# A change to a kernel

A Trainium2 kernel in raw Bass. Each change is traced through the code before it is run; then its result is given, and at the end why.

## The inputs

From the reference program:

~~~python
kernel_name = 'mk_pixart_seq_d4_seqx_r8_9d4382'
~~~

The reference program's inputs, by name, type and shape:

~~~text
x: float32 [16, 56, 128]
cond_1024: float32 [16, 128]
ctx_1024: float32 [16, 1500, 128]
L0_xcond_ln_gamma: float32 [128]
L0_xcond_ln_beta: float32 [128]
L0_xcond_Wq: float32 [128, 128]
L0_xcond_Wk: float32 [128, 128]
L0_xcond_Wv: float32 [128, 128]
L0_xcond_router_W: float32 [384, 3]
L0_xcond_router_b: float32 [3]
L0_xcond_e_w1: float32 [3, 384, 256]
L0_xcond_e_b1: float32 [3, 256]
L0_xcond_e_w2: float32 [3, 256, 128]
L0_xcond_e_b2: float32 [3, 128]
L0_xcond_gate_w1: float32 [384, 128]
L0_xcond_gate_b1: float32 [128]
L0_xcond_gate_w2: float32 [128, 128]
L0_xcond_gate_b2: float32 [128]
L0_xcond_out_w: float32 [128, 128]
L0_xcond_out_b: float32 [128]
L1_xcond_Wq: float32 [128, 128]
L1_xcond_bq: float32 [128]
L1_xcond_Wkv: float32 [128, 256]
L1_xcond_bkv: float32 [256]
L1_xcond_Wp: float32 [128, 128]
L1_xcond_bp: float32 [128]
L1_xcond_Wss_q: float32 [128, 256]
L1_xcond_bss_q: float32 [256]
L1_xcond_Wss_kv: float32 [128, 256]
L1_xcond_bss_kv: float32 [256]
L2_xcond_W_mod: float32 [128, 768]
L2_xcond_b_mod: float32 [768]
L2_xcond_W_qkv: float32 [128, 384]
L2_xcond_b_qkv: float32 [384]
L2_xcond_W_proj: float32 [128, 128]
L2_xcond_b_proj: float32 [128]
L2_xcond_W_qc: float32 [128, 128]
L2_xcond_b_qc: float32 [128]
L2_xcond_W_kvc: float32 [128, 256]
L2_xcond_b_kvc: float32 [256]
L2_xcond_W_cproj: float32 [128, 128]
L2_xcond_b_cproj: float32 [128]
L2_xcond_W_mlp1: float32 [128, 512]
L2_xcond_b_mlp1: float32 [512]
L2_xcond_W_mlp2: float32 [512, 128]
L2_xcond_b_mlp2: float32 [128]
L3_xcond_ln1_g: float32 [128]
L3_xcond_ln1_b: float32 [128]
L3_xcond_aff1_w: float32 [128, 256]
L3_xcond_aff1_b: float32 [256]
L3_xcond_ln2_g: float32 [128]
L3_xcond_ln2_b: float32 [128]
L3_xcond_aff2_w: float32 [128, 256]
L3_xcond_aff2_b: float32 [256]
L3_xcond_sa_qw: float32 [128, 128]
L3_xcond_sa_qb: float32 [128]
L3_xcond_sa_kw: float32 [128, 128]
L3_xcond_sa_kb: float32 [128]
L3_xcond_sa_vw: float32 [128, 128]
L3_xcond_sa_vb: float32 [128]
L3_xcond_sa_ow: float32 [128, 128]
L3_xcond_sa_ob: float32 [128]
L3_xcond_ca_qw: float32 [128, 128]
L3_xcond_ca_qb: float32 [128]
L3_xcond_ca_kw: float32 [128, 128]
L3_xcond_ca_kb: float32 [128]
L3_xcond_ca_vw: float32 [128, 128]
L3_xcond_ca_vb: float32 [128]
L3_xcond_ca_ow: float32 [128, 128]
L3_xcond_ca_ob: float32 [128]
L3_xcond_ffn_w1: float32 [128, 512]
L3_xcond_ffn_b1: float32 [512]
L3_xcond_ffn_w2: float32 [512, 128]
L3_xcond_ffn_b2: float32 [128]
~~~

## The kernel

This version passes the check below. Parts that the changes do not touch are left out, as marked.

~~~python
from collections import namedtuple
from contextlib import ExitStack
import concourse.bass as bass
from concourse import mybir
F32 = mybir.dt.float32
F16 = mybir.dt.float16
ALU = mybir.AluOpType
ACT = mybir.ActivationFunctionType
AX = mybir.AxisListType
B, T, D = 16, 56, 128
S = 1500
C = 12
KC = S // C
NT = 3
TC = C // NT
TK = S // NT
NH, DH = 16, 8
# ... lines 18 to 20 left out
PW = 2 * T
NP = NH // 2
R = B * T
HR = R // 2
RT = R // PW
E = 3
DFF = 4 * D
QUAD = 4
ROWS = 2 + 3 * 2 * DH
VW = 2 * DH + 2
RING = 4
UNITS = NP * NT
SC_RING = 3
MX_BANK, MX_RING = 3, 3
PV_BANK = 6
MISC_BANK = 7
# ... lines 37 to 42 stand in the diff
SLOT_MISC = {0: (True, 8), 1: (False, 0), 2: (False, 1), 3: (False, 2), 4: (False, 3), 6: (False, 4),
             8: (False, 5), 9: (False, 6), 10: (False, 7)}
MAXES = [2, 2, 2, 2, 2, 2, 2, 3, 2, 3, 2, 0]
JOIN_BANK = MX_BANK + 1
CHAIN_MISC = {5: 3, 7: 4}
# ... lines 48 to 52 left out
STACKED = 16 * 2
# ... lines 54 to 79 left out
NORM = [("mean",), ("var",), ("spread",)]
def norm(k):
    return [(kind[0], k) for kind in NORM]
HIDDEN = [("hid", j) for j in range(DFF // D)]
QK = [("q", 0), ("k", 0)]
CHAINS = {
    ("entry", 1): norm(1) + [("cq", 0)],
    ("cross", 1): [("out", 0)] + norm(2) + QK,
    ("self", 2): [("out", 0)] + norm(3) + [("cq", 0)],
    ("cross", 2): [("out", 0)] + norm(4) + HIDDEN + [("ffn", 0)] + norm(5) + QK,
    ("self", 3): [("out", 0), ("cq", 0)],
    ("cross", 3): [("out", 0)] + norm(6) + HIDDEN + [("ffn", 0), ("rows", 0)],
}
MODULATION = {1: (Q_SCALE, Q_SHIFT), 2: (SCALE_A, SHIFT_A), 3: None, 4: (SCALE_M, SHIFT_M), 5: (GAMMA_1, BETA_1),
# ... lines 94 to 102 stand in the diff
    for stage, layer, u in CHAIN_ORDER:
        chain, was = [], None
        for kind, arg in CHAINS[stage, layer]:
            fed = None
            if kind in ("var", "ffn"):
                fed = counted("step_fed_act")
            elif kind in ("spread", "q") or kind == "out" or (kind, arg) == ("hid", 0) or (kind, layer) == ("cq", 1):
# ... lines 110 to 122 stand in the diff
        for n, step in enumerate(chain):
            plan[first + n // 2, CHAIN_SLOTS[n % 2]] = step
# ... lines 125 to 131 stand in the diff
    for b in range(B - 2):
# ... lines 133 to 143 stand in the diff
        def sem(name):
            if name not in sems:
                sems[name] = stack.enter_context(nc.semaphore(name))
            return sems[name]
        def sb(name, shape, dt=F32):
            return stack.enter_context(nc.sbuf_tensor(name, shape, dt))
        PS = stack.enter_context(nc.psum_tensor("PS", [128, 8, 512], F32))
        W = {}
        first_cols = sum(w[name].shape[1] for name in FIRST_WEIGHTS)
        first_w = sb("first_w", [128, first_cols])
        at = 0
        for name in FIRST_WEIGHTS:
            W[name] = first_w[:, at:at + w[name].shape[1]].unsqueeze(1)
            at += w[name].shape[1]
        for name in WEIGHTS:
            if name not in FIRST_WEIGHTS:
                rows, cols = w[name].shape
# ... lines 161 to 163 left out
        place, nv = {}, 0
# ... lines 165 to 174 left out
        std8 = sb("std8", [PW, 2, RT // 2])
        rstd8 = sb("rstd8", [PW, 2, RT // 2])
# ... lines 177 to 190 left out
        eps = sb("eps", [128, 2])
# ... lines 192 to 199 left out
        A = [A_first[:, k, :] for k in range(4)] + [sb(f"A{i}", [128, R]) for i in range(4, 10)]
        CEN, SQ, XH = A[0], A[1], A[3]
        OALL = sb("OALL", [128, R])
# ... lines 203 to 221 left out
        q_all = sb("q_all", [128, QUAD, B, PW], F16)
        q_st = sb("q_st", [128, 2, QUAD, PW], F16)
        q_mx = sb("q_mx", [128, 2, QUAD, PW], F16)
# ... lines 225 to 231 left out
        orec = sb("orec", [128, 2 * T])
# ... lines 233 to 245 left out
        xn_b = A[1][:, 2 * T:6 * T].rearrange("p (a j t) -> p a j t", a=2, j=2)
        v2_b = A[0][0:PW, 0:4 * D].rearrange("p (a s d) -> p a s d", a=2, s=2)
# ... lines 248 to 254 left out
        def ge(eng, name, value=1):
            if not (isinstance(value, int) and value <= 0):
                eng.wait_ge(sem(name), value)
# ... lines 258 to 262 left out
        def ahead(misc, steps, bank):
            for b, k in steps:
                misc((b, 0, b), k, bank)
# ... lines 266 to 273 left out
        def pipeline(first, body):
            def at(b):
                return (b, b // 2, b % 2) if b < B else None
            first()
            for b in range(B):
                body(at(b), at(b + 1), at(b + 2), at(b + 3))
        def ge_ahead(eng, *waits):
            values = [(name, v if isinstance(v, int) else eng.snap(v)) for name, v in waits]
# ... lines 282 to 284 left out
        def ge_known(eng, *waits):
            values = [(name, v if isinstance(v, int) else eng.to_reg(v)) for name, v in waits]
            eng.wait_ge(sem("ident_done"), 1)
            for name, v in values:
                ge(eng, name, v)
        def rows_of(t, b):
            return t[:, bass.ds(b * T, T)]
        def pair(k):
# ... lines 293 to 298 stand in the diff
            return t.rearrange("p (b t) -> p b t", b=HB)
        def hspread(k, u):
            return mod[:, k, HB * u:HB * u + HB].unsqueeze(2).to_broadcast([128, HB, T])
        def by_batch(t):
            return t[:, :].rearrange("p (b t) -> p b t", b=B)
        def spread(k):
            return mod[:, k, :].unsqueeze(2).to_broadcast([128, B, T])
        block = stack.enter_context(nc.Block())
        def cross_of(layer):
            if layer == 1:
                return dict(n=0, norm=0, mod=True, kw=W["L1_xcond_Wkv"][:, 0, 0:D], vw=W["L1_xcond_Wkv"][:, 0, D:2 * D],
# ... lines 310 to 326 left out
        SELF = {
# ... lines 328 to 334 left out
        FFN = {
# ... lines 336 to 339 left out
        LNS = [("x_in", 0), ("x0", 0), ("x1", 1), ("x2_self", 1), ("x2_cross", 1), ("x2", 0), ("x3_cross", 0)]
# ... lines 341 to 348 left out
        def _(sp):
            sp.dma_start(xrows[:, :, :], x.rearrange("b t d -> (b t) d").rearrange("(k p) d -> p k d", p=PW))\
              .then_inc(sem("x_loaded"), 16)
            sp.dma_start(cond_sb[:, :], cond).then_inc(sem("cond_loaded"), 16)
# ... lines 353 to 359 left out
            for layer in range(layers):
                n0 = B * (layer - 1)
                def fetch(dst, b, signal):
                    rows = ctx[bass.ds(b, 1)].rearrange("o (p c) d -> (o p) c d", p=KC)
# ... lines 364 to 421 left out
                def q_stack(u, rows=(0, 1)):
                    lo, hi = HB * u, HB * u + HB
                    sp.wait_ge(sem("q_out"), WRITTEN * (2 * (layer - 1) + u + 1))
                    for a in rows:
                        sp.dma_start(q_all[64 * a + 2:64 * a + ROWS, :, lo:hi, :].rearrange("p k b n -> p k (b n)"),
                                     q_dram[QUAD * a:QUAD * a + QUAD, :, :, lo:hi, :]
                                     .rearrange("k d j b n -> (d j) k (b n)")).then_inc(sem("q_stacked"), 16)
                def q_ready(u):
                    sp.wait_ge(sem("q_stacked"), STACKED * (2 * (layer - 1) + u + 1))
# ... lines 431 to 437 left out
                def q_max(batch):
                    ge(sp, "max_ready", UNITS * (n0 + batch[0] - 1))
                    q_for(batch, q_mx, "q_mx_loaded")
# ... lines 441 to 446 left out
                def first():
                    load((0, 0, 0))
                    load((1, 0, 1))
                    keys_first(0)
                    if layer == 1:
# ... lines 452 to 462 stand in the diff
                    q_max((1, 0, 1))
                def attend(batch, following, behind, third):
                    b, i, p = batch
                    if following:
# ... lines 467 to 471 left out
                    if behind:
                        q_max(behind)
# ... lines 474 to 488 left out
            sp.wait_ge(sem("stored"), 32)
        @block.gpsimd
        def _(pool):
            pool.memset(ident[:, :], 0.0).then_inc(sem("ident_zero"), 1)
            pool.memset(mean_w[:, :], 1.0 / D).then_inc(sem("consts"), 1)
            pool.memset(to_dims[:, :, :], 0.0).then_inc(sem("consts"), 1)
            pool.memset(eps[:, 0:1], 1e-5).then_inc(sem("consts"), 1)
            pool.memset(eps[:, 1:2], 1e-6).then_inc(sem("consts"), 1)
# ... lines 497 to 505 left out
            pool.memset(q_all[:, :, :, :], 0.0).then_inc(sem("consts"), 1)
            pool.wait_ge(sem("consts"), 8)
            def qk_copy(batch):
# ... lines 509 to 511 left out
                pool.tensor_copy(qk_b[:, p, :], rows_of(A[5], b)).then_inc(sem("qk_copied"), 1)
# ... lines 513 to 550 left out
            def cross_copies(layer, rest):
                cr = cross_of(layer)
# ... lines 553 to 590 left out
                def first():
# ... lines 592 to 612 left out
        def _(act):
# ... lines 614 to 616 left out
            def norm_steps(k):
# ... lines 618 to 620 left out
                for u in range(2):
                    act.wait_ge(sem("ln_var"), 2 * k + u + 1)
                    act.activation(std8[:, u, :], PS[0:PW, 4 + u, 0:RT // 2], ACT.Sqrt,
                                   bias=eps[0:PW, LNS[k][1]:LNS[k][1] + 1]).then_inc(sem("ln_std"), 1)
            norm_steps(0)
            act.wait_ge(sem("turned"), 1)
            for u in range(2):
                act.wait_ge(sem("ln_done"), u + 1)
                act.activation(halves(A[4])[:, u, :], halves(XH)[:, u, :], ACT.Identity, scale=col("L0_xcond_ln_gamma"),
                               bias=col("L0_xcond_ln_beta")).then_inc(sem("nx_done"), 1)
# ... lines 631 to 645 left out
            def l0_exp(batch):
                b, i, p, r = batch
                act.wait_ge(sem("neg0_done"), b + 1)
                act.activation(p0[:, p, :].rearrange("q (t k) -> q t k", t=NT), PS[0:T, 3 * p:3 * p + 3, 0:TK], ACT.Exp,
                               bias=neg0[:, p:p + 1], accum_out=sum0[:, p:p + 1]).then_inc(sem("p0_done"), 1)
# ... lines 651 to 671 left out
            def preparation(layer):
                cr = cross_of(layer)
                n0 = B * cr["n"]
                def misc(batch, k, bank=MISC_BANK):
                    b, i, p = batch
                    n = n0 + b
                    kind, t = MISC[k]
                    if kind == "T":
                        act.wait_ge(sem("cxT_ready"), NT * n + t + 1)
                        dst = cxT[:, TK * t:TK * t + TK]
                        if cr["mod"]:
                            if t == 0:
                                act.wait_ge(sem("mod_copied"), b + 1)
                            act.activation(dst, PS[:, bank, 0:TK], ACT.Identity, scale=mod_b[:, p, 0:1],
                                           bias=mod_b[:, p, 1:2]).then_inc(sem("cxT_done"), 1)
                        else:
                            act.activation(dst, PS[:, bank, 0:TK], ACT.Copy).then_inc(sem("cxT_done"), 1)
                    elif kind == "K":
                        act.wait_ge(sem("k_ready"), NT * n + t + 1)
                        ge(act, "k_lo_done", NT * (n - 2) + t + 1)
                        act.activation(k_full[:, p, TK * t:TK * t + TK], PS[:, bank, 0:TK], ACT.Identity, bias=cr["kb"])\
                           .then_inc(sem("k_full_done"), 1)
                    else:
                        act.wait_ge(sem("v_ready"), NT * n + t + 1)
                        act.activation(v_sb[:, p, TC * t:TC * t + TC, :, 0:2 * DH],
                                       PS[0:KC, bank, :].rearrange("p (c r d) -> p c r d", c=TC, r=NP), ACT.Copy)\
                           .then_inc(sem("v_done"), 1)
# ... lines 699 to 705 left out
            for e in range(E):
                act.wait_ge(sem("router_shifted"), e + 1)
                act.activation(A[e][:, :], A[e][:, :], ACT.Exp).then_inc(sem("router_exp"), 1)
            misc1 = preparation(1)
            for k in range(2 * E + 1):
                bias = col("L0_xcond_e_b1", k) if k < 2 * E else col("L0_xcond_gate_b1")
                if layers > 1:
                    ahead(misc1, AHEAD[3 * k:3 * k + 1], DENSE_BANK)
# ... lines 714 to 716 left out
                act.activation(halves(A[7]), pair(1 + k % 2), ACT.Identity, bias=bias).then_inc(sem("hid_z"), 1)
                act.activation(halves(A[8]), pair(1 + k % 2), ACT.Tanh, bias=half[:, k:k + 1], scale=0.5)\
                   .then_inc(sem("hid_tanh"), 1)
                if layers > 1:
                    ahead(misc1, AHEAD[3 * k + 1:3 * k + 3], DENSE_BANK)
            act.wait_ge(sem("gate_ready"), 1)
            act.activation(halves(A[7]), pair(0), ACT.Tanh, bias=half[:, 7:8], scale=0.25).then_inc(sem("gate_tanh"), 1)
# ... lines 724 to 731 stand in the diff
                       .then_inc(sem("step_done_act"), 1)
            def work_on(step):
                if step.kind == "mean":
                    act.wait_ge(sem(step.done[0]), step.done[1])
                    act.activation(sq_h, cen_h, ACT.Square).then_inc(sem("step_fed_act"), 1)
# ... lines 737 to 742 stand in the diff
                ge(act, "q_out", WRITTEN * n)
                ge(act, "dve_consts", DVE_CONSTS)
                act.activation(qh[:, :, h, :], hbatch(cq_h), ACT.Copy, scale=mask[:, h:h + 1]).then_inc(sem("q_high"), 1)
            def cross(layer):
                cr = cross_of(layer)
                n0 = B * cr["n"]
                misc = preparation(layer)
                plan = CROSS_PLAN[layer]
                def shift_rows(batch):
                    b, i, p = batch
                    act.wait_ge(sem(f"q_loaded{p}"), 16 * (B // 2 * cr["n"] + i + 1))
                    act.wait_ge(sem("shift_ready"), n0 + b + 1)
                    act.activation(q_st[64:66, p, :, :], PS[64:66, MX_BANK, 0:QUAD * PW].rearrange("p (k n) -> p k n", k=QUAD),
                                   ACT.Copy).then_inc(sem("shift_done1"), 1)
                def attend(batch, following, behind, _):
                    b, i, p = batch
                    for c in range(C):
# ... lines 760 to 766 left out
                        for u in range(2):
                            act.wait_ge(sem("scores_ready"), 2 * n + u + 1)
                            act.activation(probs[:, c % RING, u * HR:(u + 1) * HR],
                                           PS[0:KC, (2 * c + u) % SC_RING, 0:HR], ACT.Exp).then_inc(sem("exp_done"), 1)
# ... lines 771 to 779 left out
            def self_attention(layer):
                s = SELF[layer][0]
                misc = preparation(layer)
                def exponentials(batch):
# ... lines 784 to 786 left out
                    act.activation(s_sh[p], s_sh[p], ACT.Exp).then_inc(sem("ss_exp"), 1)
                def back(batch):
                    b, i, p = batch
                    n = B * s + b
                    act.wait_ge(sem("spT_ready"), n + 1)
                    ge(act, "spv_ready", n)
# ... lines 793 to 801 stand in the diff
                def both(b, n):
# ... lines 803 to 809 stand in the diff
                    beside(b, 2)
# ... lines 811 to 819 stand in the diff
                cross(1)
            if layers > 2:
                self_attention(2)
                cross(2)
            if layers > 3:
                self_attention(3)
                cross(3)
                whole("cross", 3, 1)
        @block.tensor
        def _(pe):
            mm = pe.matmul
            def linear(dst, weights, rows, signal):
                for u in range(2):
                    for k, (wt, r) in enumerate(zip(weights, rows)):
# ... lines 834 to 842 left out
            def norm_steps(k):
# ... lines 844 to 846 left out
                for u in range(2):
                    mm(pair(0)[:, u, :], mean_w[:, :], halves(X)[:, u, :], start=True, stop=True).then_inc(sem("ln_mean"), 1)
# ... lines 849 to 867 left out
            pe.transpose(PS[:, 7, 0:D], W["L0_xcond_Wk"][:, 0, :], ident[:, :]).then_inc(sem("wkT_ready"), 1)
# ... lines 869 to 943 left out
            def preparation(layer):
                cr = cross_of(layer)
                n0 = B * cr["n"]
                def misc(batch, k, bank=MISC_BANK, behind_step=None):
                    b, i, p = batch
                    n = n0 + b
                    kind, t = MISC[k]
                    if behind_step:
                        pe.wait_ge(sem(behind_step.done[0]), behind_step.done[1])
                    if k == 0:
                        ge(pe, "v_done", NT * n)
                    else:
                        was, wt = MISC[k - 1]
                        if was == "K":
                            pe.wait_ge(sem("k_full_done"), NT * n + wt + 1)
                        else:
                            ge(pe, {"T": "cxT_done", "V": "v_done"}[was], NT * n + wt + 1)
                    if kind == "T":
                        if t == 0:
                            if cr["norm"] is None:
                                pe.wait_ge(sem(f"cx_loaded{p}"), LOADED * (B // 2 * cr["n"] + i + 1))
                            else:
                                pe.wait_ge(sem("cx_normed"), n + 1)
                        for c in range(TC):
                            last = pe.transpose(PS[:, bank, c * KC:(c + 1) * KC], cx[:, p, TC * t + c, :],
                                                ident[0:KC, 0:KC])
                        last.then_inc(sem("cxT_ready"), 1)
                    elif kind == "K":
                        pe.wait_ge(sem("cxT_done"), NT * n + t + 1)
                        mm(PS[:, bank, 0:TK], cr["kw"], cxT[:, TK * t:TK * t + TK], start=True, stop=True)\
                            .then_inc(sem("k_ready"), 1)
                    else:
                        pe.wait_ge(sem("cxT_done"), NT * n + t + 1)
                        for c in range(TC):
                            k0 = (TC * t + c) * KC
                            last = mm(PS[0:KC, bank, c * D:(c + 1) * D], cxT[:, k0:k0 + KC], cr["vw"],
                                      start=True, stop=True)
                        last.then_inc(sem("v_ready"), 1)
# ... lines 982 to 993 left out
            for k in range(2 * E + 1):
# ... lines 995 to 1001 left out
                if k < 2 * E:
                    wts = [w1[:, k // 2, j, (k % 2) * D:(k % 2 + 1) * D] for j in range(3)]
                else:
                    wts = [W["L0_xcond_gate_w1"][:, j, :] for j in range(3)]
# ... lines 1006 to 1023 left out
            def evacuated(layer, batch, k):
                kind, t = MISC[k]
                return {"T": "cxT_done", "K": "k_full_done", "V": "v_done"}[kind], NT * (B * (layer - 1) + batch[0]) + t + 1
            def multiply(step, bank):
                kind, layer, u = step.kind, step.layer, step.u
                f = FFN.get(layer)
                dst = PS[:, bank, 0:HR]
                chain = STEPS[step.stage, layer, u]
                k = chain.index(step)
                if k:
                    pe.wait_ge(sem(chain[k - 1].done[0]), chain[k - 1].done[1])
                if step.fed:
                    pe.wait_ge(sem(step.fed[0]), step.fed[1])
                if step.stage == "entry" and kind == "mean":
                    ge(pe, "x0")
                if kind == "out":
                    wt = cross_of(layer)["ow"] if step.stage == "cross" else SELF[layer][3]
                    last = mm(dst, wt, hcols(A[5], u), start=True, stop=True)
                elif kind == "mean":
                    last = mm(dst, mean_w[:, :], hcols(X, u), start=True, stop=True)
                elif kind == "var":
                    for j in range(RT // 2):
                        last = mm(PS[0:PW, bank, j:j + 1], sq_h[:, j * PW:(j + 1) * PW], mean_w[:, 0:1], start=True, stop=True)
                elif kind == "spread":
                    for j in range(RT // 2):
                        last = mm(PS[:, bank, j * PW:(j + 1) * PW], rstd8[:, u, j:j + 1].to_broadcast([PW, 128]),
                                  ident[0:PW, 0:PW], start=True, stop=True)
                elif kind == "hid":
                    last = mm(dst, W[f[0]][:, 0, step.arg * D:(step.arg + 1) * D], hcols(A[4], u), start=True, stop=True)
                elif kind == "ffn":
                    for j in range(4):
                        last = mm(dst, W[f[2]][:, j, :], hid_h[j], start=(j == 0), stop=(j == 3))
                elif kind == "q":
                    last = mm(dst, SELF[layer + 1][1][0], hcols(A[4], u), start=True, stop=True)
                elif kind == "k":
                    last = mm(dst, SELF[layer + 1][1][1], hcols(A[4], u), start=True, stop=True)
                elif kind == "cq":
                    last = mm(dst, CROSS_Q[layer][0], cq_input(layer, u), start=True, stop=True)
                else:
                    for j in range(RT // 2):
                        last = pe.transpose(PS[0:PW, bank, j * D:(j + 1) * D],
                                            X[:, u * HR + j * PW:u * HR + (j + 1) * PW], ident[:, :])
                last.then_inc(sem("step_ready"), 1)
            def cross(layer):
                cr = cross_of(layer)
                n0 = B * cr["n"]
                plan = CROSS_PLAN[layer]
                if layer > 1:
                    pe.wait_ge(sem("so_out"), B * (layer - 1))
# ... lines 1073 to 1077 left out
                misc = preparation(layer)
                def unit(batch, u, joined=None):
                    b, i, p = batch
                    n = n0 + b
                    if joined is not None and u == 1:
# ... lines 1083 to 1095 stand in the diff
                    b, i, p = batch
                    pe.wait_ge(sem("split_done"), n0 + b + 1)
                    pe.wait_ge(sem("max_done"), UNITS * (n0 + b + 1))
                    for r in range(NP):
                        a, k = r // QUAD, r % QUAD
                        last = mm(PS[64 * a:64 * a + 2, MX_BANK, k * PW:k * PW + PW], msplit[:, r, :],
# ... lines 1102 to 1126 left out
                def scores(batch, c):
                    b, i, p = batch
                    n = C * (n0 + b) + c
                    if c == 0:
                        pe.wait_ge(sem(f"q_loaded{p}"), 16 * (B // 2 * cr["n"] + i + 1))
# ... lines 1132 to 1141 left out
                def first():
# ... lines 1143 to 1145 left out
                def beside(batch, c, behind):
                    step = plan.get((batch[0], c))
                    if step:
                        before = CHAIN_MISC[c]
# ... lines 1150 to 1177 left out
                pipeline(first, attend)
            def self_attention(layer):
                s, wts, _, ow, _ = SELF[layer]
                misc = preparation(layer)
                def turn(batch):
                    b, i, p = batch
                    if b == 0:
                        pe.wait_ge(sem("attn_out"), PAIRS * (layer - 1))
                    ge_ahead(pe, ("ss_exp", B * s + b + 1))
                    for rb in range(NP):
                        last = pe.transpose(PS[0:PW, 4, rb * T:(rb + 1) * T],
                                            s_sh[p][:, 2 * rb:2 * rb + 2, :].rearrange("p h t -> p (h t)"), ident[0:T, 0:T])
                    last.then_inc(sem("spT_ready"), 1)
                def front(batch, before=None):
# ... lines 1192 to 1228 stand in the diff
                    values(b)
                    beside(b, 1)
                    beside(b, 2)
                def back(b):
                    turn(b)
                    ge(pe, "so_out", B * s + b[0])
                    values(b)
# ... lines 1236 to 1242 stand in the diff
            if layers > 2:
                self_attention(2)
                cross(2)
            if layers > 3:
                self_attention(3)
                cross(3)
                pe.wait_ge(sem("attn_out"), 3 * PAIRS)
                whole("cross", 3, 1)
        @block.vector
        def _(dve):
            chain = [0]
            def then(instruction):
                chain[0] += 1
                instruction.then_inc(sem("dve_chain"), 1)
                dve.wait_ge(sem("dve_chain"), chain[0])
            dve.wait_ge(sem("xT_ready"), 1)
            dve.tensor_copy(halves(X), pair(0)).then_inc(sem("x_in"), 1)
            def norm_steps(k):
# ... lines 1261 to 1264 left out
                for u in range(2):
                    dve.wait_ge(sem("ln_std"), 2 * k + u + 1)
                    dve.reciprocal(rstd8[:, u, :], std8[:, u, :]).then_inc(sem("ln_rstd"), 1)
# ... lines 1268 to 1277 left out
            dve.tensor_copy(wkT[:, :], PS[:, 7, 0:D]).then_inc(sem("turned"), 1)
            def modulate(dst, scale, shift, signal, k):
                dve.wait_ge(sem("ln_done"), 2 * (k + 1))
                then(dve.tensor_tensor(by_batch(dst), by_batch(XH), spread(scale), ALU.mult))
                dve.tensor_tensor(by_batch(dst), by_batch(dst), spread(shift), ALU.add).then_inc(sem(signal), 1)
# ... lines 1283 to 1286 left out
            dve.tensor_scalar(siluT[:, :], siluT[:, :], 0.5, None, ALU.mult).then_inc(sem("silu_done"), 1)
# ... lines 1288 to 1414 left out
            for k in range(2 * E + 1):
# ... lines 1416 to 1419 left out
                dve.scalar_tensor_tensor(out=(OALL, A[3])[k % 2][:, :], in0=A[8][:, :], scalar=1.0, in1=A[7][:, :],
                                         op0=ALU.add, op1=ALU.mult).then_inc(sem("hid_done"), 1)
                if k == 1:
                    router_probs()
                if k >= 2 and k % 2 == 0:
# ... lines 1425 to 1428 left out
                    if e == 0:
                        dve.tensor_tensor(A[6][:, :], A[6][:, :], A[0][:, :], ALU.mult).then_inc(sem("expert_done"), 1)
                    else:
                        then(dve.tensor_tensor(A[9][:, :], A[9][:, :], A[e][:, :], ALU.mult))
                        dve.tensor_tensor(A[6][:, :], A[6][:, :], A[9][:, :], ALU.add).then_inc(sem("expert_done"), 1)
# ... lines 1434 to 1439 left out
            dve.scalar_tensor_tensor(out=X[:, :], in0=A[8][:, :], scalar=0.5, in1=X[:, :],
                                     op0=ALU.mult, op1=ALU.add).then_inc(sem("x0"), 1)
            dve.wait_ge(sem("x0"), 1)
            def feed(step):
                layer, u = step.layer, step.u
                if step.stage == "cross":
                    dve.wait_ge(sem("attn_out"), PAIRS * (layer - 1) + PAIRS // 2 * (u + 1))
                    bias = cross_of(layer)["vb"]
                else:
                    dve.wait_ge(sem("so_out"), B * (layer - 2) + HB * (u + 1))
                    bias = SELF[layer][2][2]
                dve.tensor_scalar(hcols(A[5], u), hcols(OALL, u), bias, None, ALU.add).then_inc(sem("step_fed"), 1)
            def evacuate(step, bank):
                kind, layer, u = step.kind, step.layer, step.u
                src, xs = PS[:, bank, 0:HR], hcols(X, u)
# ... lines 1455 to 1462 stand in the diff
                    if kind == "out":
                        bias = cross_of(layer)["ob"] if step.stage == "cross" else SELF[layer][4]
                    else:
                        bias = col(FFN[layer][3])
                    gate = {("self", "out"): GATE_A, ("cross", "ffn"): GATE_M}.get((step.stage, kind)) if layer == 2 else None
                    if gate is None:
                        dve.scalar_tensor_tensor(out=xs, in0=src, scalar=bias, in1=xs, op0=ALU.add, op1=ALU.add)\
                           .then_inc(sem("step_done"), 1)
                    else:
                        dve.tensor_scalar(xh_h, src, bias, None, ALU.add).then_inc(sem("step_done"), 1)
                        dve.wait_ge(sem("step_done"), step.done[1])
                        then(dve.tensor_tensor(hbatch(xh_h), hbatch(xh_h), hspread(gate, u), ALU.mult))
                        dve.tensor_tensor(xs, xs, xh_h, ALU.add).then_inc(sem("step_fed"), 1)
                elif kind == "mean":
                    dve.tensor_tensor(cen_h, xs, src, ALU.subtract).then_inc(sem("step_done"), 1)
                elif kind == "spread":
                    dve.tensor_tensor(xh_h, cen_h, src, ALU.mult).then_inc(sem("step_done"), 1)
                    if MODULATION[step.arg]:
                        scale, shift = MODULATION[step.arg]
                        dst = hbatch(hcols(A[4], u))
                        dve.wait_ge(sem("step_done"), step.done[1])
                        then(dve.tensor_tensor(dst, hbatch(xh_h), hspread(scale, u), ALU.mult))
                        dve.tensor_tensor(dst, dst, hspread(shift, u), ALU.add).then_inc(sem("step_fed"), 1)
                elif kind == "q":
                    dve.tensor_scalar(hcols(A[5], u), src, SELF[layer + 1][2][0], QSCALE, ALU.add, ALU.mult)\
                       .then_inc(sem("step_done"), 1)
                elif kind == "k":
                    dve.tensor_scalar(hcols(A[6], u), src, SELF[layer + 1][2][1], None, ALU.add).then_inc(sem("step_done"), 1)
                elif kind == "cq":
                    dve.tensor_scalar(cq_h, src, CROSS_Q[layer][1], QSCALE, ALU.add, ALU.mult).then_inc(sem("step_done"), 1)
                else:
                    dve.tensor_copy(out_rows[u], PS[0:PW, bank, :].rearrange("p (k d) -> p k d", d=D))\
                       .then_inc(sem("step_done"), 1)
# ... lines 1496 to 1503 left out
            def cross(layer):
                cr = cross_of(layer)
                n0 = B * cr["n"]
                plan = CROSS_PLAN[layer]
# ... lines 1508 to 1529 left out
                def finish(batch):
# ... lines 1531 to 1537 left out
                    dve.scalar_tensor_tensor(out=acc[:, :, p, :], in0=pv[:, :, 1, :], scalar=head_mask[:, 1:2],
                                             in1=acc[:, :, p, :], op0=ALU.mult, op1=ALU.add).then_inc(sem("attn_read"), 1)
                def divide(i):
                    n = PAIRS * cr["n"] + i
                    dve.wait_ge(sem("pair_ready"), n + 1)
                    dve.reciprocal(orec[:, :], PS[:, JOIN_BANK, PW:2 * PW]).then_inc(sem("orec_done"), 1)
# ... lines 1544 to 1546 left out
                def first():
# ... lines 1548 to 1578 left out
                        divide(PAIRS - 1)
                pipeline(first, attend)
            def self_attention(layer):
                s, _, bs, _, ob = SELF[layer]
                def front(batch):
# ... lines 1584 to 1590 stand in the diff
                    ge(dve, "ss_shifted", n)
                    mx_u = s_mx[:, :].rearrange("p (u h) -> p u h", u=2)
                    dve.tensor_reduce(mx_u, sc, AX.X, ALU.max).then_inc(sem("ss_max"), 1)
                    ge(dve, "spT_ready", n - 1)
                    dve.wait_ge(sem("ss_max"), n + 1)
                    dve.tensor_tensor(s_sh[p].rearrange("p (u h) t -> p u h t", u=2), sc,
                                      mx_u.unsqueeze(3).to_broadcast([T, 2, NP, T]), ALU.subtract)\
                       .then_inc(sem("ss_shifted"), 1)
                def back(batch):
# ... lines 1600 to 1621 stand in the diff
                batches(front, both, back)
            def whole(stage, layer, u):
# ... lines 1624 to 1630 stand in the diff
                cross(1)
            if layers > 2:
                self_attention(2)
                cross(2)
            if layers > 3:
                self_attention(3)
                cross(3)
                whole("cross", 3, 1)
# ... lines 1639 to 1653 left out
~~~

## The check

Each version is built for the chip and then run in the instruction-level simulator with its race detector on. The run must end, and the outputs must be finite and agree with the reference within bounds. A version can fail by a data race, a semaphore race, a deadlock, NaN or inf, wrong values, a read of memory that it has not written, or a refusal by the build. The simulator fills memory that was never written with NaN and refuses most reads of bytes that still belong to an earlier tile.

## Change 1, to the kernel above

~~~diff
--- before.py
+++ after.py
@@ -37,6 +37,7 @@
 MISC = [("T", 0), ("T", 1), ("T", 2), ("K", 0), ("K", 1), ("K", 2), ("V", 0), ("V", 1), ("V", 2)]
 AHEAD = [(0, k) for k in range(9)] + [(1, k) for k in range(8)]
 DENSE_BANK, SELF_BANK = 0, 5
+CHAIN_BANK, SV_BANK, SELF_PV = 7, 6, D
 CX_ROWS = ((0, 112), (112, KC))
 LOADED = 16 * len(CX_ROWS)
 HB = B // 2
@@ -94,9 +95,9 @@
               6: (GAMMA_2, BETA_2)}
 CHAIN_ORDER = [("entry", 1, 0), ("entry", 1, 1), ("cross", 1, 0), ("cross", 1, 1), ("self", 2, 0), ("self", 2, 1),
                ("cross", 2, 0), ("cross", 2, 1), ("self", 3, 0), ("self", 3, 1), ("cross", 3, 0), ("cross", 3, 1)]
-Step = namedtuple("Step", "stage layer u kind arg ready done fed")
+Step = namedtuple("Step", "stage layer u kind arg ready done fed root")
 def chain_steps():
-    steps, count = {}, dict(step_ready=0, step_done=0, step_done_act=0, step_fed=0, step_fed_act=0)
+    steps, count = {}, dict(step_ready=0, step_done=0, step_done_act=0, step_fed=0, step_fed_act=0, step_root=0)
     def counted(name):
         count[name] += 1
         return name, count[name]
@@ -110,13 +111,15 @@
                 fed = counted("step_fed")
             elif kind == "mean" and ((was == "out" and stage == "self") or (was == "ffn" and layer == 2)):
                 fed = counted("step_fed")
-            done = counted("step_done_act" if kind in ("var", "hid") else "step_done")
-            chain.append(Step(stage, layer, u, kind, arg, counted("step_ready"), done, fed))
+            done = counted("step_done_act" if kind == "hid" else "step_done")
+            root = [counted("step_root")[1] for _ in range(2)] if kind == "var" else None
+            chain.append(Step(stage, layer, u, kind, arg, counted("step_ready"), done, fed, root))
             was = kind
         steps[stage, layer, u] = chain
     return steps
 STEPS = chain_steps()
 CHAIN_SLOTS = (5, 7)
+EXP_LN = "natural_log_exp_and_others"
 def cross_plan(layer):
     plan = {}
     for chain, first in ((STEPS["entry" if layer == 1 else "self", layer, 1], 1), (STEPS["cross", layer, 0], HB + 1)):
@@ -125,7 +128,7 @@
     return plan
 def self_plan(layer):
     plan = {}
-    for chain, first in ((STEPS["cross", layer - 1, 1], 0), (STEPS["self", layer, 0], HB + 1)):
+    for chain, first in ((STEPS["cross", layer - 1, 1], 0), (STEPS["self", layer, 0], HB)):
         for n, step in enumerate(chain):
             plan[first + n // 2, 2 * (n % 2)] = step
     free = []
@@ -133,11 +136,11 @@
         due = -(-len(AHEAD) * (b + 1) // (B - 2))
         free += [(b, place) for place in (1, 0, 2) if (b, place) not in plan][:due - len(free)]
     plan.update(zip(sorted(free), AHEAD))
-    order = sorted(plan)
-    return {at: (plan[at], plan[order[n - 1]] if n else None) for n, at in enumerate(order)}
+    return plan
 CROSS_PLAN = {layer: cross_plan(layer) for layer in (1, 2, 3)}
 SELF_PLAN = {layer: self_plan(layer) for layer in (2, 3)}
 SPLIT_BATCH = 4
+SPLIT_SELF = {layer: HB + len(CHAINS["self", layer]) // 2 for layer in (2, 3)}
 def build(nc, x, cond, ctx, w, out, layers=4):
     with ExitStack() as stack:
         sems = {}
@@ -293,6 +296,9 @@
             return PS[:, 2 * k:2 * k + 2, 0:HR]
         def halves(t):
             return t.rearrange("p (u r) -> p u r", u=2) if isinstance(t, bass.AP) else t[:, :].rearrange("p (u r) -> p u r", u=2)
+        def mx_loads(layer, batch):
+            b, i, p = batch
+            return 16 * ((HB - 1 + p) * (layer - 1) + i + p)
         def hcols(t, u):
             return t[:, u * HR:(u + 1) * HR]
         def hbatch(t):
@@ -452,11 +458,10 @@
                         keys_first(1)
                     for p in range(2):
                         ge(sp, f"q_loaded{p}", 16 * HB * (layer - 1))
-                        ge(sp, f"q_mx_loaded{p}", 16 * HB * (layer - 1))
+                        ge(sp, f"q_mx_loaded{p}", 16 * (HB - 1 + p) * (layer - 1))
                     q_out(0)
                     q_stack(0)
                     q_ready(0)
-                    q_max((0, 0, 0))
                     q_scores((0, 0, 0))
                     if layer > 1:
                         keys_first(1)
@@ -724,8 +729,10 @@
             def evacuate(step, bank):
                 if step.kind == "var":
                     act.wait_ge(sem(step.ready[0]), step.ready[1])
-                    act.activation(std8[:, step.u, :], PS[0:PW, bank, 0:RT // 2], ACT.Sqrt,
-                                   bias=eps[0:PW, LNS[step.arg][1]:LNS[step.arg][1] + 1]).then_inc(sem("step_done_act"), 1)
+                    act.activation(std8[:, 0, :], PS[0:PW, bank, 0:RT // 2], ACT.Ln,
+                                   bias=eps[0:PW, LNS[step.arg][1]:LNS[step.arg][1] + 1]).then_inc(sem("step_root"), 1)
+                    act.wait_ge(sem("step_root"), step.root[0])
+                    act.activation(std8[:, 1, :], std8[:, 0, :], ACT.Exp, scale=-0.5).then_inc(sem("step_root"), 1)
                 elif step.kind == "hid":
                     act.wait_ge(sem(step.ready[0]), step.ready[1])
                     act.activation(hid_h[step.arg], PS[:, bank, 0:HR], ACT.Identity, bias=col(FFN[step.layer][1], step.arg))\
@@ -737,6 +744,7 @@
                 elif (step.kind, step.arg) == HIDDEN[-1]:
                     act.wait_ge(sem(step.done[0]), step.done[1])
                     act.activation(hidden, hidden, FFN[step.layer][4]).then_inc(sem("step_fed_act"), 1)
+                    act.preload_act_table_set(EXP_LN)
             def q_high(layer, u, h):
                 n = 2 * (layer - 1) + u
                 ge(act, *STEPS["entry" if layer == 1 else "self", layer, u][-1].done)
@@ -793,9 +801,9 @@
                     act.activation(pT_b, PS[0:PW, 4, 0:NP * T], ACT.Copy).then_inc(sem("spT_done"), 1)
                 def beside(b, place):
                     if (b[0], place) in SELF_PLAN[layer]:
-                        item, _ = SELF_PLAN[layer][b[0], place]
+                        item = SELF_PLAN[layer][b[0], place]
                         if isinstance(item, Step):
-                            evacuate(item, SELF_BANK)
+                            evacuate(item, CHAIN_BANK)
                             work_on(item)
                         else:
                             ahead(misc, [item], SELF_BANK)
@@ -803,7 +811,7 @@
                     back(b)
                     beside(b, 0)
                     exponentials(n)
-                    if b[0] == B - 4:
+                    if b[0] == SPLIT_SELF[layer]:
                         q_high(layer, 0, 0)
                         q_high(layer, 0, 1)
                     beside(b, 1)
@@ -811,9 +819,10 @@
                 batches(exponentials, both, back)
             def whole(stage, layer, u):
                 for step in STEPS[stage, layer, u]:
-                    evacuate(step, SELF_BANK)
+                    evacuate(step, CHAIN_BANK)
                     work_on(step)
             if layers > 1:
+                act.preload_act_table_set(EXP_LN)
                 whole("entry", 1, 0)
                 q_high(1, 0, 0)
                 q_high(1, 0, 1)
@@ -1083,13 +1092,17 @@
                         pe.wait_ge(sem("attn_out"), PAIRS * cr["n"] + joined)
                     t, a, k = u // NP, u % 2, u % NP // 2
                     if u == 0:
-                        pe.wait_ge(sem(f"q_mx_loaded{p}"), 16 * (B // 2 * cr["n"] + i + 1))
+                        if b:
+                            pe.wait_ge(sem(f"q_mx_loaded{p}"), mx_loads(layer, batch))
+                        else:
+                            pe.wait_ge(sem("q_stacked"), STACKED * (2 * (layer - 1) + 1))
                         ge(pe, "shift_done", n)
                         ge(pe, "shift_done1", n)
                     if u % NP == 0:
                         pe.wait_ge(sem(f"k_stacked{t}"), STACKED * (n + 1))
                     ge(pe, "max_done", UNITS * n + u + 1 - MX_RING)
-                    mm(PS[0:PW, MX_BANK + u % MX_RING, 0:TK], q_mx[64 * a:64 * a + ROWS, p, k, :],
+                    rows = slice(64 * a, 64 * a + ROWS)
+                    mm(PS[0:PW, MX_BANK + u % MX_RING, 0:TK], q_mx[rows, p, k, :] if b else q_all[rows, k, 0, :],
                        k_st[64 * a:64 * a + ROWS, p, k, TK * t:TK * t + TK], start=True, stop=True)\
                         .then_inc(sem("max_ready"), 1)
                 def shift(batch):
@@ -1192,37 +1205,37 @@
                     b, i, p = batch
                     n = B * s + b
                     pe.wait_ge(sem("self_copied"), 3 * (n + 1))
-                    ge(pe, "sv_done", n)
-                    mm(PS[0:PW, 6, 0:D], xn_b[:, p, :, :].rearrange("p j t -> p (j t)"), wts[2], start=True, stop=True)\
-                        .then_inc(sem("sv_ready"), 1)
                     ge(pe, "ss_shifted", n - 1)
                     for u in range(2):
-                        if u and before:
-                            turn(before)
+                        if u:
+                            ge(pe, "sv_done", n)
                             ge(pe, "so_out", n - 1)
+                            mm(PS[0:PW, SV_BANK, 0:D], xn_b[:, p, :, :].rearrange("p j t -> p (j t)"), wts[2],
+                               start=True, stop=True).then_inc(sem("sv_ready"), 1)
+                            if before:
+                                turn(before)
                         last = mm(PS[0:T, 2 * p + u, 0:HR], q_b[:, p, :],
                                   km_b[:, p, NP * u:NP * u + NP, :].rearrange("p h t -> p (h t)"), start=True, stop=True)
                     last.then_inc(sem("ss_ready"), 1)
                 def values(batch):
                     b, i, p = batch
                     ge_ahead(pe, ("spT_done", B * s + b + 1))
+                    pe.wait_ge(sem("sv_done"), B * s + min(b + 2, B))
                     for k in range(2):
                         for h in range(2):
                             for g in range(NG):
                                 wt = (v2_b[:, p, h, :], pair_mask[:, h, :])[k]
-                                last = mm(PS[32 * g:32 * g + 32, 7, k * T:(k + 1) * T], wt[:, 32 * g:32 * g + 32],
+                                last = mm(PS[32 * g:32 * g + 32, SV_BANK, SELF_PV + k * T:SELF_PV + (k + 1) * T], wt[:, 32 * g:32 * g + 32],
                                           pT_b[:, (2 * g + h) * T:(2 * g + h + 1) * T], start=(h == 0), stop=(h == 1),
                                           skip_group_check=True)
                     last.then_inc(sem("spv_ready"), 1)
                 def beside(b, place):
                     if (b[0], place) in SELF_PLAN[layer]:
-                        item, was = SELF_PLAN[layer][b[0], place]
+                        item = SELF_PLAN[layer][b[0], place]
                         if isinstance(item, Step):
-                            if was is not None and not isinstance(was, Step):
-                                ge(pe, *evacuated(layer, (was[0], 0, was[0]), was[1]))
-                            multiply(item, SELF_BANK)
+                            multiply(item, CHAIN_BANK)
                         else:
-                            misc((item[0], 0, item[0]), item[1], SELF_BANK, was if isinstance(was, Step) else None)
+                            ahead(misc, [item], SELF_BANK)
                 def both(b, n):
                     front(n, b)
                     beside(b, 0)
@@ -1236,7 +1249,7 @@
                 batches(front, both, back)
             def whole(stage, layer, u):
                 for step in STEPS[stage, layer, u]:
-                    multiply(step, SELF_BANK)
+                    multiply(step, CHAIN_BANK)
             if layers > 1:
                 whole("entry", 1, 0)
                 cross(1)
@@ -1455,8 +1468,15 @@
                 if kind == "hid":
                     return
                 if kind == "var":
-                    dve.wait_ge(sem(step.done[0]), step.done[1])
-                    dve.reciprocal(rstd8[:, u, :], std8[:, u, :]).then_inc(sem("step_fed"), 1)
+                    root, half_vr = std8[:, 1, :], rstd8[:, 1 - u, :]
+                    dve.wait_ge(sem("step_root"), step.root[1])
+                    dve.scalar_tensor_tensor(out=half_vr, in0=PS[0:PW, bank, 0:RT // 2],
+                                             scalar=eps[0:PW, LNS[step.arg][1]:LNS[step.arg][1] + 1], in1=root,
+                                             op0=ALU.add, op1=ALU.mult).then_inc(sem("step_done"), 1)
+                    dve.wait_ge(sem("step_done"), step.done[1])
+                    then(dve.scalar_tensor_tensor(out=half_vr, in0=half_vr, scalar=-0.5, in1=root, op0=ALU.mult, op1=ALU.mult))
+                    dve.scalar_tensor_tensor(out=rstd8[:, u, :], in0=half_vr, scalar=1.5, in1=root,
+                                             op0=ALU.add, op1=ALU.mult).then_inc(sem("step_fed"), 1)
                     return
                 dve.wait_ge(sem(step.ready[0]), step.ready[1])
                 if kind in ("out", "ffn"):
@@ -1584,7 +1604,7 @@
                     b, i, p = batch
                     n = B * s + b
                     dve.wait_ge(sem("sv_ready"), n + 1)
-                    dve.tensor_tensor(v2_b[:, p, :, :], PS[0:PW, 6, 0:D].unsqueeze(1).to_broadcast([PW, 2, D]),
+                    dve.tensor_tensor(v2_b[:, p, :, :], PS[0:PW, SV_BANK, 0:D].unsqueeze(1).to_broadcast([PW, 2, D]),
                                       pair_mask[:, :, :], ALU.mult).then_inc(sem("sv_done"), 1)
                     dve.wait_ge(sem("ss_ready"), n + 1)
                     sc = PS[0:T, 2 * p:2 * p + 2, 0:HR].rearrange("p u (h t) -> p u h t", h=NP)
@@ -1600,22 +1620,22 @@
                     b, i, p = batch
                     n = B * s + b
                     dve.wait_ge(sem("spv_ready"), n + 1)
-                    dve.reciprocal(orec[:, 0:T], PS[:, 7, T:2 * T]).then_inc(sem("so_rec"), 1)
+                    dve.reciprocal(orec[:, 0:T], PS[:, SV_BANK, SELF_PV + T:SELF_PV + 2 * T]).then_inc(sem("so_rec"), 1)
                     dve.wait_ge(sem("so_rec"), n + 1)
-                    dve.tensor_tensor(rows_of(OALL, b), PS[:, 7, 0:T], orec[:, 0:T], ALU.mult).then_inc(sem("so_out"), 1)
+                    dve.tensor_tensor(rows_of(OALL, b), PS[:, SV_BANK, SELF_PV:SELF_PV + T], orec[:, 0:T], ALU.mult).then_inc(sem("so_out"), 1)
                 def beside(b, place):
                     if (b[0], place) in SELF_PLAN[layer]:
-                        item, _ = SELF_PLAN[layer][b[0], place]
+                        item = SELF_PLAN[layer][b[0], place]
                         if isinstance(item, Step):
-                            evacuate(item, SELF_BANK)
+                            evacuate(item, CHAIN_BANK)
                 def both(b, n):
-                    item, _ = SELF_PLAN[layer].get((b[0], 0), (None, None))
+                    item = SELF_PLAN[layer].get((b[0], 0))
                     if isinstance(item, Step) and item.kind == "out":
                         feed(item)
                     front(n)
                     beside(b, 0)
                     back(b)
-                    if b[0] == B - 4:
+                    if b[0] == SPLIT_SELF[layer]:
                         q_low(layer, 0)
                     beside(b, 1)
                     beside(b, 2)
@@ -1624,7 +1644,7 @@
                 for step in STEPS[stage, layer, u]:
                     if step.kind == "out":
                         feed(step)
-                    evacuate(step, SELF_BANK)
+                    evacuate(step, CHAIN_BANK)
             if layers > 1:
                 whole("entry", 1, 0)
                 q_low(1, 0)
~~~

### Trace

1. Hunks in order.
- Constants: CHAIN_BANK=7, SV_BANK=6, SELF_PV=128.
- Step gains `root`. "var" now counts done on step_done, plus two step_root counts.
- EXP_LN name.
- self_plan: the self chain starts at HB=8 instead of 9, and the `was` entry is dropped. SPLIT_SELF is new.
- mx_loads helper.
- SP: the q_mx_loaded waits change and `q_max((0, 0, 0))` is removed.
- ACT var: Ln then Exp into std8[:,0] and std8[:,1]. Two `preload_act_table_set` calls. Chain steps move from bank 5 to bank 7. q_high moves to SPLIT_SELF.
- PE unit: batch 0 reads q_all after q_stacked.
- PE front and values: V projection and PV share bank 6, with new waits.
- PE beside: `behind_step` and `evacuated` waits go.
- DVE var: a Newton step reading PSUM, with scratch rstd8[:,1-u]. back reads bank 6, columns 128..240.

2. q_mx_loaded counts. Per layer SP now loads batch 1 in first(), then `q_max(behind)` for batches 2..15: parity 0 gets 7 loads, parity 1 gets 8. This matches `16*(HB-1+p)*(layer-1)`. mx_loads in layer 1: b=1 gives 16·1, b=2 gives 16·1, b=3 gives 16·2, b=14 gives 16·7, b=15 gives 16·8. In layer 2, b=2 gives 16·8 and b=1 gives 16·9. The removed call carried `ge(sp, "max_ready", UNITS*(n0-1))`, guarding q_mx slot 0. The next writer of slot 0, q_max of batch 2, waits max_ready ≥ 24·(n0+1), which is stronger. The counts agree.

3. q_all read by PE for b=0. The wait is q_stacked ≥ 32·(2(layer-1)+1), the value q_ready(0) uses. Can later increments meet it instead? The next increments come from q_stack(1), issued after SP's own `q_ready(0)` wait, and it writes batches 8..15 only. Rows 2..49 and 66..113 come from q_stack. Rows 0,1 and 64,65 come from `pool.memset(q_all...)`, so the bytes are written. Whether PE is ordered behind that memset rests on "consts" waits that are left out. The operand is F16 in SBUF, shape [50,112], starting at partition 0 or 64 like k_st. The next layer's q_stack(0) follows q_out, which comes after this layer's attention. Nothing open in the printed lines.

4. Var counts. done is now step_done, and DVE increments step_done once in the var branch, so the count keeps pace. ACT no longer increments step_done_act for var, and chain_steps no longer counts it. step_root gets two counts and two increments per var step. ACT waits root[0] between Ln and Exp, and DVE waits root[1]. The spread's fed is the last DVE `step_fed`, as before. For multiply(spread), `chain[k-1].done` now fires after the DVE PSUM read, and that read follows root[1], so it also covers ACT's Ln read of the bank.

5. Var values and operands. With v=var+eps and r=exp(-0.5·ln v): half_vr=v·r, then -0.5·v·r², then (1.5-0.5·v·r²)·r. That is one Newton step for 1/sqrt(v). The first op has one PSUM tensor input, an SBUF pointer scalar and an SBUF in1, all at partition 0. The three DVE ops are chained by `step_done` and `then`. The Trainium skill, ScalarE: Activation LUTs, lists natural_log_exp_and_others as holding exp and ln. It does not say how `preload_act_table_set` is built.

6. Shared scratch std8 and rstd8[:,1-u]. Can two chains have var/spread in flight together? Cross plans place one chain at batches 1.. and the other at 9..; the longest, ("cross",2), has 14 steps, which is 7 batches: 9..15. Self plans: ("cross",2,1) covers batches 0..6, and the self chain starts at 8. Chains never overlap. A later var's ACT write of std8 waits its step_ready, which PE raises only after the earlier chain's spread, which itself waited `step_fed`. The scratch write to rstd8[:,1-u] likewise follows step_ready of a later matmul than the spread that read it. The order holds.

7. Var PSUM read in cross. There the step's bank is passed by left-out lines, and the wait that lets the next misc matmul reuse it is probably `behind_step.done`; those lines are left out. Since done now follows both PSUM readers, any wait on it is sufficient.

8. Bank 7 between chains. multiply with k=0 has no chain wait, only `fed`. At self layer 2, batch 0, "out" of ("cross",1,1) writes bank 7. Its fed waits attn_out ≥ 8, and DVE raises it after all earlier DVE evacuations in program order. In cross, bank 7 is MISC_BANK, read by ACT. SLOT_MISC carries items for later batches, which end before batch 15; turn(0) also waits attn_out. The first self-chain "out" at batch 8 waits step_fed from DVE's feed, issued after the previous chain's last DVE evacuation and behind so_out ≥ 8. When cross(2) begins, misc writes bank 7 again. The self chain now ends at batch 10 (5 steps: 8,8,9,9,10) and cross waits so_out ≥ 16. For whole("entry",1,0), bank 7 replaces 5 behind `ge(pe,"x0")`. In self-attention bank 5 now has misc only, serialised by misc's own waits, so the dropped `was` waits had no other purpose.

9. Feed timing at batch 8. feed waits so_out ≥ B·(layer-2)+8. For layer 2 that is 8: back(0..7) ran in earlier both() trips, so it is met. For layer 3 the value is 24, and with s=1 back(7) brings so_out to 24. feed writes A[5] columns 0..448, which Pool reads for batches 0..7; front(8) had already waited on self_copied for batch 8. No cycle arises. SPLIT_SELF: layer 2 gives 8+2=10, where cq sits at (10,0). Layer 3 gives 8+1=9, with cq at (8,2). q_high waits on cq's done, which DVE raises in beside(b,0) at or before that trip.

10. Bank 6, now shared. front(n) writes columns 0..128 after sv_done ≥ n (the read of V for n-1) and so_out ≥ n-1 (back(n-2) finished reading). back(n-1) on DVE waits spv_ready, from values(n-1), which follows this matmul on PE. values(b) waits sv_done ≥ B·s+min(b+2,16): b=0 needs 2, raised by DVE front(1) after sv_ready 2. For b=14 and b=15 it needs 16. The earlier PV reader back(b-1) is covered by front(b+1)'s so_out ≥ b, and for b=15 by `ge(pe,"so_out",B*s+b[0])`. Is there a cycle at front? For n=5: sv_done 5 and so_out 4 both come from DVE both(3), which depends only on PE both(3). None.

11. Written-bits in bank 6. Per quadrant g and k: start=True for h=0, accumulate for h=1, groups closed in sequence. k=1's start clears bits, not k=0's finished data. The V matmul never falls inside a group. Columns end at 128+112=240 ≤ 512. The Trainium skill, PSUM — Partial Sum Buffer, warns about different row tiles in one bank; all of these operands start at partition 0.

12. Weighing. No wait count disagrees, no cycle was found, and the arithmetic is equivalent. The riskiest new access is values() writing bank 6 while DVE reads the V projection there; `pe.wait_ge(sem("sv_done"), B * s + min(b + 2, B))` closes it, with `ge(pe, "so_out", n - 1)` closing the reverse. Remaining doubt lies in left-out waits around bank 7 and q_all. The version is expected to pass.

Verdict before the run: it passes the check (chance of passing: 72 in 100).

### Result

The version passed the check. It also gave the right result on a Trainium2 chip.

## Why change 1 passed

A near version failed with a data race:

~~~text
PsumBankConflict: PSUM bank conflict (core 0): PE WRITE(PS) and the earlier DVE READ(PS) both use PSUM bank 6, partitions 0-31, and nothing orders them: the earlier instruction is DVE instruction #1092 and engine PE is only synchronized with DVE instructions through #1091.
Prior Instruction I-28389 : DVE TensorTensor wait:S[sv_ready]>=2 out=[dt.float32@A_first_set+256:[[3584, 112], [1, 256]]] in=[dt.float32@PS_set+3072:[[4096, 112], [0, 2], [1, 128]], dt.float32@pair_mask_set:[[256, 112], [1, 256]]] op=AluOpType.mult  update:S[sv_done]++1
[cut]
~~~

From that version to this one:

~~~diff
--- before.py
+++ after.py
@@ -1206,12 +1206,13 @@
                     n = B * s + b
                     pe.wait_ge(sem("self_copied"), 3 * (n + 1))
-                    ge(pe, "sv_done", n)
-                    mm(PS[0:PW, SV_BANK, 0:D], xn_b[:, p, :, :].rearrange("p j t -> p (j t)"), wts[2], start=True, stop=True)\
-                        .then_inc(sem("sv_ready"), 1)
                     ge(pe, "ss_shifted", n - 1)
                     for u in range(2):
-                        if u and before:
-                            turn(before)
+                        if u:
+                            ge(pe, "sv_done", n)
                             ge(pe, "so_out", n - 1)
+                            mm(PS[0:PW, SV_BANK, 0:D], xn_b[:, p, :, :].rearrange("p j t -> p (j t)"), wts[2],
+                               start=True, stop=True).then_inc(sem("sv_ready"), 1)
+                            if before:
+                                turn(before)
                         last = mm(PS[0:T, 2 * p + u, 0:HR], q_b[:, p, :],
                                   km_b[:, p, NP * u:NP * u + NP, :].rearrange("p h t -> p (h t)"), start=True, stop=True)
@@ -1220,4 +1221,5 @@
                     b, i, p = batch
                     ge_ahead(pe, ("spT_done", B * s + b + 1))
+                    pe.wait_ge(sem("sv_done"), B * s + min(b + 2, B))
                     for k in range(2):
                         for h in range(2):
~~~

The riskiest place is PSUM bank 6, now shared by the V projection (columns 0..127) and `values` (columns 128..239). The rule comes from the Trainium skill, PSUM — Partial Sum Buffer: two engines on one bank × quadrant collide even at disjoint columns. The message applies the same rule.

I-28389 is DVE's read of `PS[0:PW, SV_BANK, 0:D]` for batch 1: it waits `sv_ready>=2`, PS_set+3072 is 6·512, and A_first_set+256 is slot p=1 of v2_b. The PE write is cut from the message. It is likely the first matmul of `values(0)`, into partitions 0-31, since the next V matmul already waits `sv_done` ≥ 2. There `values(0)` waited only on ACT's `spT_done`. The added `pe.wait_ge(sem("sv_done"), B * s + min(b + 2, B))` demands 2 for b=0, which is that read's own increment.

The other hunk puts the V matmul behind `ge(pe, "so_out", n - 1)`, so it follows DVE's reads in back(n-2); that fault alone was not run. In the kernel before the change, `values` wrote bank 7, apart from V in bank 6.

The trace in hindsight. The forecast was right. Step 10 decided it: it named the `sv_done` wait, counted 2 for b=0 and 16 for b=14 and 15, and named the `so_out` wait for the reverse order.

Step 9 is false in one clause: "DVE raises in beside(b,0)". That holds for layer 2, (10,0); in layer 3 cq sits at (8,2) and is raised in beside(8,2).

Left-out lines carried step 3 (where q_stack(1) is called, the "consts" waits), step 7 (`behind_step.done`, a guess), step 8 (SLOT_MISC use, PAIRS=8, other users of bank 7), step 9 (s=1) and step 10 (`batches`). The pass settles those doubts for the checker, and that `preload_act_table_set` builds.

To carry over. When a matmul output moves into a PSUM bank that another engine reads, even at other columns, check each PE write against every reader of that bank in both directions, including the read for the next batch of a pipelined loop.
